# A change to a kernel

A Trainium2 kernel in raw Bass. Each change is traced through the code before it is run; then its result is given, and at the end why.

## The inputs

From the reference program:

~~~python
kernel_name = 'mk_prb_d1_jaxref_r4_b98e42'
~~~

The reference program's inputs, by name, type and shape:

~~~text
L0_attn_x: float32 [1, 4096, 256]
L0_attn_in_proj_w: float32 [1024, 256]
L0_attn_conv_w: float32 [512, 1, 4]
L0_attn_conv_b: float32 [512]
L0_attn_x_proj_w: float32 [48, 512]
L0_attn_dt_proj_w: float32 [512, 16]
L0_attn_dt_proj_b: float32 [512]
L0_attn_A_log: float32 [512, 16]
L0_attn_D_param: float32 [512]
L0_attn_out_proj_w: float32 [256, 512]
L0_ffn_wqkv: float32 [2, 256, 1536]
L0_ffn_q_scale: float32 [2, 64]
L0_ffn_k_scale: float32 [2, 64]
L0_ffn_wo: float32 [2, 512, 256]
L0_ffn_ln_g: float32 [2, 256]
L0_ffn_ln_b: float32 [2, 256]
L0_ffn_w1: float32 [2, 256, 1364]
L0_ffn_b1: float32 [2, 1364]
L0_ffn_w2: float32 [2, 682, 256]
L0_ffn_b2: float32 [2, 256]
~~~

## The kernel

This version passes the check below. Parts that the changes do not touch are left out, as marked.

~~~python
import numpy as np
import concourse.bass as bass
from concourse import mybir
from contextlib import ExitStack
P = 128
TOKENS, D = 4096, 256
T = 512
CHUNKS = TOKENS // T
WIN = 128
NW = T // WIN
FT = D // P
INNER = 512
NJ = INNER // P
STATES = 16
TAPS = 4
# ... lines 16 to 21 left out
NH = -(-HID // P)
LAST = HID - (NH - 1) * P
LAYERS = 2
EPS = 1e-5
UNITS = STATES * NJ
GROUP = 2
# ... lines 28 to 34 stand in the diff
C_CB = C_CW + NJ * TAPS
C_DTB = C_CB + NJ
C_DP = C_DTB + NJ
C_LG = C_DP + NJ
C_LB = C_LG + LAYERS * FT
C_B1A = C_LB + LAYERS * FT
C_B1G = C_B1A + LAYERS * NH
NPAR = C_B1G + LAYERS * NH
PE_ORDER = """
# ... lines 44 to 60 stand in the diff
s(0,1) pT(0,0) s(0,2) turn(q,1) conv(0) turn(k,1) pT(0,1) s(0,3) conv(1) o(0,0) conv(2) pT(0,2) s(1,0)
o(0,1) conv(3) start(0) start(1) pT(0,3) s(1,1) o(0,2) pT(1,0) o(0,3) turn(q,2) s(1,2) pT(1,1) dt(0)
dt(1) dt(2) dt(3) turn(k,2) o(1,0) s(1,3) pT(1,2) o(1,1) dtmax u scan wo(0) scan s(2,0) scan pT(1,3)
s(2,1) o(1,2) scan scan turn(q,3) pT(2,0) o(1,3) s(2,2) scan scan pT(2,1) o(2,0) s(2,3) pT(2,2)
turn(k,3) wo(1) scan o(2,1) stats(0) scan hn(0) s(3,0) scan scan scan pT(2,3) o(2,2) h(0,0) h(0,1) scan
scan h(0,2) h(0,3) scan h(0,4) h(0,5) s(3,1) scan scan pT(3,0) w2(0) scan scan o(2,3) scan turn(q,4)
s(3,2) pT(3,1) scan turn(k,4) o(3,0) scan s(3,3) pT(3,2) o(3,1) scan wo(2) scan s(4,0) pT(3,3) scan
s(4,1) o(3,2) scan scan turn(q,5) pT(4,0) s(4,2) o(3,3) pT(4,1) scan scan s(4,3) o(4,0) scan pT(4,2)
turn(k,5) wo(3) scan o(4,1) stats(1) scan hn(1) scan s(5,0) pT(4,3) scan scan h(1,0) scan h(1,1) scan
h(1,2) o(4,2) h(1,3) scan h(1,4) scan h(1,5) scan scan s(5,1) w2(1) pT(5,0) o(4,3) scan scan scan s(5,2)
turn(q,6) scan turn(k,6) scan pT(5,1) o(5,0) s(5,3) scan pT(5,2) o(5,1) wo(4) scan s(6,0) scan pT(5,3)
o(5,2) s(6,1) scan scan pT(6,0) o(5,3) turn(q,7) s(6,2) scan scan turn(k,7) pT(6,1) wo(5) o(6,0) s(6,3)
pT(6,2) o(6,1) stats(2) scan hn(2) scan s(7,0) pT(6,3) scan scan h(2,0) h(2,1) h(2,2) o(6,2) scan scan
h(2,3) h(2,4) h(2,5) scan s(7,1) pT(7,0) w2(2) scan s(7,2) o(6,3) scan pT(7,1) scan s(7,3) o(7,0)
pT(7,2) scan wo(6) scan scan scan o(7,1) pT(7,3) o(7,2) +norm(0) +xn(0) skip gate o(7,3) +turn(q,0)
+turn(k,0) branch(0) wo(7) stats(3) hn(3) branch(1) h(3,0) +s(0,0) h(3,1) h(3,2) h(3,3) +norm(1) h(3,4)
h(3,5) w2(3) +xn(1)
"""
ACT_ORDER = """
s(0,1) xnT(1) q(1) pT(0,0) s(0,2) in(0) k(1) in(1) pT(0,1) in(2) s(0,3) in(3) heads(1) pT(0,2) s(1,0)
pT(0,3) silu s(1,1) xdbl q(2) pT(1,0) v(1) dt(0) dt(1) s(1,2) pT(1,1) dt(2) dt(3) k(2) oT(0) softplus
s(1,3) pT(1,2) dA dA dA heads(2) dA dA s(2,0) pT(1,3) q(3) s(2,1) pT(2,0) v(2) dA dA s(2,2) oT(1)
pT(2,1) dA k(3) s(2,3) pT(2,2) dA dA heads(3) s(3,0) hT(0) dA pT(2,3) dA dA h(0,0) h(0,1) dA h(0,2)
h(0,3) dA h(0,4) h(0,5) dA s(3,1) dA dA dA x2T(0) pT(3,0) q(4) v(3) dA dA k(4) dA dA s(3,2) pT(3,1)
oT(2) dA s(3,3) pT(3,2) heads(4) dA s(4,0) pT(3,3) dA s(4,1) q(5) pT(4,0) dA dA dA dA v(4) s(4,2) oT(3)
pT(4,1) k(5) dA dA s(4,3) pT(4,2) heads(5) hT(1) dA dA dA dA s(5,0) h(1,0) h(1,1) h(1,2) dA dA h(1,3)
h(1,4) h(1,5) dA dA pT(4,3) dA s(5,1) pT(5,0) dA dA x2T(1) q(6) oT(4) v(5) dA s(5,2) k(6) dA dA dA dA
pT(5,1) s(5,3) pT(5,2) dA heads(6) dA s(6,0) pT(5,3) s(6,1) pT(6,0) q(7) v(6) dA dA oT(5) dA s(6,2) k(7)
pT(6,1) s(6,3) pT(6,2) heads(7) dA dA dA hT(2) s(7,0) pT(6,3) dA h(2,0) h(2,1) h(2,2) dA h(2,3) h(2,4)
h(2,5) dA dA s(7,1) dA dA dA pT(7,0) v(7) s(7,2) pT(7,1) dA oT(6) s(7,3) z(0) z(1) pT(7,2) z(2) pT(7,3)
+xnT(0) z(3) +q(0) +k(0) oT(7) +v(0) hT(3) +heads(0) h(3,0) h(3,1) h(3,2) +s(0,0) h(3,3) h(3,4) h(3,5)
"""
POOL_ORDER = """
halo q(1) turn(q,1) turn(k,1) q(2) silu scan turn(q,2) turn(k,2) scan scan q(3) turn(q,3) scan scan scan
scan turn(k,3) stats(0) scan q(4) scan scan scan scan scan scan scan scan scan scan scan scan turn(q,4)
turn(k,4) scan scan scan scan q(5) scan scan scan scan scan turn(q,5) turn(k,5) scan scan stats(1) scan
scan scan scan scan scan scan q(6) scan scan scan scan scan turn(q,6) scan turn(k,6) scan scan scan scan
scan scan scan q(7) turn(q,7) turn(k,7) stats(2) scan scan outer(0) scan scan scan scan scan scan scan
scan scan scan +norm(0) carry +q(0) scan scan +turn(q,0) +turn(k,0) stats(3) outer(1) +norm(1) scan scan
"""
SP_ORDER = """
k(1) xdbl k(2) wo(0) q(3) scan scan k(3) scan scan scan scan scan scan wo(1) scan scan scan v(3) scan
# ... lines 103 to 109 stand in the diff
    for word in order.split():
        name, _, args = word.lstrip("+").rstrip(")").partition("(")
        out.append((int(word[0] == "+"), name, *(int(a) if a.isdigit() else a for a in args.split(",") if a)))
    return out
def build(nc, io):
# ... lines 115 to 117 left out
    ctx = ExitStack()
    def sb(name, shape, dt=f32):
        return ctx.enter_context(nc.sbuf_tensor(name, shape, dt))
    inw = sb("inw", [P, FT, 2 * INNER])
    xpw = sb("xpw", [P, NJ, XROWS])
    dtw = sb("dtw", [XROWS, INNER])
    outw = sb("outw", [P, NJ, D])
    wo = sb("wo", [P, LAYERS, NJ, D])
    w1 = sb("w1", [P, LAYERS, FT, 2 * HID])
    w2 = sb("w2", [P, LAYERS, NH, D])
    par = sb("par", [P, NPAR])
    qks = sb("qks", [P, LAYERS, 4, DH])
    ident = sb("ident", [P, P])
# ... lines 131 to 136 left out
    xtok = sb("xtok", [P, NW, D])
    tab = sb("tab", [P, 2, 4, DH])
    bc = sb("bc", [P, 2, GROUP, 2, T])
    xnT = sb("xnT", [P, FT, 1 + T])
    xin = sb("xin", [P, NJ, TAPS - 1 + T])
    halo = sb("halo", [P, NJ, TAPS - 1])
    xconv = sb("xconv", [P, NJ, T])
    dt_sb = sb("dt_sb", [P, NJ, T])
    xdbl = sb("xdbl", [XROWS, T])
    dA = sb("dA", [P, DA_RING, T])
    hb = sb("hb", [P, H_RING, T])
    state = sb("state", [P, UNITS])
    X = sb("X", [P, NW, D])
    stats = sb("stats", [P, NW, 2, 6])
    mv = sb("mv", [P, NW, 2])
    rstd = sb("rstd", [P, NW])
    x2T = sb("x2T", [P, FT, 1 + T])
# ... lines 154 to 165 left out
    pT = sb("pT", [P, 2, 4, WIN])
    o_sb = sb("o_sb", [P, HEADS * DH])
    oT = sb("oT", [P, NJ, WIN])
    sh = sb("sh", [P, LAYERS, NW, P])
    stats2 = sb("stats2", [P, 2, 2, 6])
    mv2 = sb("mv2", [P, 2, 2])
    rstd2 = sb("rstd2", [P, 2])
    hn = sb("hn", [P, 2, D])
# ... lines 174 to 189 stand in the diff
    mask0_ready = Signal("mask0_ready", 1)
    tab_loaded = [Signal(f"tab_loaded{s}", D16 * LAYERS * NW // 2) for s in range(2)]
    wqkv_loaded = [Signal(f"w{c}_loaded", D16 * LAYERS) for c in "qkv"]
    bc_stored = Signal("bc_stored", D16)
    bc_loaded = [Signal(f"bc_loaded{s}", D16 * NGROUPS // 2) for s in range(2)]
    shifted = [Signal(f"shifted{w}", D16 * LAYERS) for w in range(NW)]
    carried = [Signal(f"carried{w}", D16 * LAYERS) for w in range(NW)]
    out_stored = [Signal(f"out_stored{h}", D16) for h in range(2)]
    stats_ready = Signal("stats_ready", NW)
    mv_ready = Signal("mv_ready", NW)
    eps_added = Signal("eps_added", 2)
    rstd_ready = Signal("rstd_ready", 2)
    xn_ready = Signal("xn_ready", NW)
    x0_ready = Signal("x0_ready", NW)
    full = [ctx.enter_context(nc.semaphore(f"bank_full{b}")) for b in range(BANKS)]
# ... lines 205 to 209 left out
    conv_step = Signal("conv_step", NJ * (TAPS - 1))
# ... lines 211 to 213 left out
    dtmin_ready = Signal("dtmin_ready", NJ)
    dtexp_ready = Signal("dtexp_ready", NJ)
    dtlog_ready = Signal("dtlog_ready", NJ)
    dt_ready = Signal("dt_ready", NJ)
    u_ready = Signal("u_ready", NJ)
    dA_ready = Signal("dA_ready", UNITS)
    dBx_ready = Signal("dBx_ready", SUMS)
# ... lines 221 to 228 stand in the diff
    branch_added = Signal("branch_added", 2)
    outer_added = Signal("outer_added", 2)
    xnT_carried = Signal("xnT_carried", 1)
    x2T_carried = Signal("x2T_carried", 1)
    NA = LAYERS * NW
# ... lines 234 to 263 left out
    consts_loaded = ctx.enter_context(nc.semaphore("consts_loaded"))
    weights_loaded = ctx.enter_context(nc.semaphore("weights_loaded"))
    memory_set = ctx.enter_context(nc.semaphore("memory_set"))
    casts_done = ctx.enter_context(nc.semaphore("casts_done"))
    a_exp = ctx.enter_context(nc.semaphore("a_exp"))
    a_ready = ctx.enter_context(nc.semaphore("a_ready"))
# ... lines 270 to 273 left out
    for later, stage, *n in stages_of(PE_ORDER):
        if stage == "xnT":
            group(("xnT", n[0]), (xnT_ready, n[0] + 1))
# ... lines 277 to 286 left out
        elif stage == "heads":
# ... lines 288 to 295 left out
        elif stage == "oT":
            group(("oT", n[0]), (oT_ready, n[0] + 1))
        elif stage == "wo":
            group(("wo", n[0]), (x1_ready, n[0] + 1))
        elif stage == "hT":
            group(("hT", n[0]), (hT_ready, FT * (n[0] + 1)))
        elif stage == "h":
            group(("h", *n), (hid_ready, n[0] * NH + n[1] + 1))
        elif stage == "w2":
            group(("w2", n[0]), (x2_ready, n[0] + 1))
        elif stage == "x2T":
            group(("x2T", n[0]), (x2T_ready, n[0] + 1))
# ... lines 308 to 313 left out
    at = {group_: n for n, group_ in enumerate(passes)}
    def bank(it, name):
        return ring[at[it, name] % BANKS]
    def freed(it, name):
        n = at[it, name] - BANKS
        if n < 0:
            return memory_set, N_SET
        before, reader = passes[n]
        sig, count = emptied[reader]
        return sig.at(before, count)
    def done(it, name):
        return full[at[it, name] % BANKS], 1
    def filled(it, name):
        if (it, name) not in at:
# ... lines 328 to 333 stand in the diff
    def heads_of(p):
        first = 4 * (p // 2) + p % 2
        return first, first + 2
    def run_pass(order, of_chunk, c):
# ... lines 338 to 340 left out
    block = ctx.enter_context(nc.Block())
    def prime(eng, signals):
        for s in signals:
            eng.sem_inc(s.sem, s.per_chunk)
# ... lines 345 to 351 stand in the diff
        sp.dma_start(hb[:, 0, :], io["mask"]).then_inc(consts_loaded, D16)
        sp.dma_start(hb[:, 1, 0:2 * WIN], io["mask0"]).then_inc(consts_loaded, D16)
        def stages(it):
            def load_x(h):
                sp.wait_ge(*outer_added.at(it, h - 1))
                sp.sem_inc(passed, 1)
                rows = io["x"][bass.ds(it * T + h * 2 * WIN, 2 * WIN), :]
# ... lines 359 to 363 left out
            def load_wqkv(l, i):
                sp.wait_ge(*filled(it, ("qkv"[i], NW - 1 if l else NA - 1)))
                sp.sem_inc(passed, 1)
                sp.dma_start(wqkv[:, :, i * 512:(i + 1) * 512], io["wqkv"][:, l, :, i * 512:(i + 1) * 512])\
                  .then_inc(wqkv_loaded[i].sem, D16)
            def load_tab(a):
                sp.wait_ge(*tabs_ready.at(it, a - 1))
                sp.sem_inc(passed, 1)
                sp.dma_start(tab[:, a % 2, :, :],
                             io["tab"][bass.ds(it * T + (a % NW) * WIN, WIN), :, :])\
                  .then_inc(tab_loaded[a % 2].sem, D16)
            def load_bc(g):
                sp.wait_ge(*hC_ready.at(it, (g - 1) * NJ))
                sp.sem_inc(passed, 1)
                rows = 2 * GROUP
# ... lines 379 to 381 left out
            def shift(l, w):
                a = l * NW + w
                sp.wait_ge(*x1_ready.at(it, a + 1))
                sp.sem_inc(passed, 1)
                sp.wait_ge(*hn_ready.at(it, hn_reads(l, w)))
                sp.sem_inc(passed, 1)
                sp.dma_start(sh[1:P, l, w, :], X[0:P - 1, w, P:D]).then_inc(shifted[w].sem, D16)
                sp.wait_ge(*hn_ready.at(it, hn_carry(l, w)))
                sp.sem_inc(passed, 1)
                sp.dma_start(sh[0:1, l, (w + 1) % NW, :], X[P - 1:P, w, P:D]).then_inc(carried[w].sem, D16)
            def hn_reads(l, w):
                return 4 * (l * 2 + w // 2) + 4 - hn_ready.per_chunk
            def hn_carry(l, w):
                if w == NW - 1:
                    return 4 * (l * 2) + 4
                return hn_reads(l, w + 1)
            def store_bc():
                sp.wait_ge(*xdbl_ready.at(it, 1))
                sp.sem_inc(passed, 1)
                sp.wait_ge(*bc_loaded[0].at(it, 0))
                sp.sem_inc(passed, 1)
                sp.wait_ge(*bc_loaded[1].at(it, 0))
                sp.sem_inc(passed, 1)
                sp.dma_start(scratch, xdbl[0:2 * STATES, :]).then_inc(bc_stored.sem, D16)
                sp.wait_ge(*bc_stored.at(it, D16))
                sp.sem_inc(passed, 1)
# ... lines 408 to 410 left out
            def scan_step():
                scans[0] += 1
                g, rest = divmod(scans[0] - 2, GROUP * NJ)
                if rest == 0 and 0 < g < NGROUPS - 1:
                    load_bc(g + 1)
            def projected(i, a):
                if i == 1 and 1 <= a < NA - 1:
# ... lines 418 to 423 stand in the diff
                    sp.sem_inc(passed, 1)
                else:
                    sp.wait_ge(*x2_ready.at(it, NF))
                    sp.sem_inc(passed, 1)
                rows = io["out"][bass.ds(it * T + h * 2 * WIN, 2 * WIN), :]
                sp.dma_start(rows.rearrange("(w p) d -> p w d", p=P), X[:, 2 * h:2 * h + 2, :])\
# ... lines 430 to 436 stand in the diff
            sp.dma_start(wqkv[:, :, i * 512:(i + 1) * 512], io["wqkv"][:, 0, :, i * 512:(i + 1) * 512])\
              .then_inc(wqkv_loaded[i].sem, D16)
        for dst, src in [(inw, io["inw"]), (xpw, io["xpw"]), (wo, io["wo"]), (w1, io["w1"]), (w2, io["w2"]),
                         (outw, io["outw"])]:
            sp.dma_start(dst[tuple(slice(None) for _ in dst.shape)], src).then_inc(weights_loaded, D16)
        sp.dma_start(dtw[2 * STATES:XROWS, :], io["dtw"]).then_inc(weights_loaded, D16)
        sp.wait_ge(memory_set, N_SET)
        for c in range(0, CHUNKS):
            run_pass(SP_ORDER, of_chunk, c)
        sp.wait_ge(*out_stored[0].at(CHUNKS - 1, D16))
        sp.wait_ge(*out_stored[1].at(CHUNKS - 1, D16))
# ... lines 448 to 454 stand in the diff
                    x2_ready])
        dve.wait_ge(consts_loaded, N_CONST * D16)
        dve.wait_ge(memory_set, N_SET)
        dve.tensor_copy(mask[:, :, :], hb[:, 0, :].rearrange("p (s k) -> p s k", s=2)).then_inc(casts_done, 1)
        dve.tensor_copy(mask0[:, :], hb[:, 1, 0:2 * WIN]).then_inc(casts_done, 1)
        dve.tensor_copy(identb[:, :], ident[:, :]).then_inc(casts_done, 1)
        dve.wait_ge(casts_done, 3)
        def stages(it):
            def u_of(j):
                return xin[:, j, TAPS - 1:]
            def dBx(m):
                g, j, _ = unit(2 * m)
                if m % NJ == 0:
                    dve.wait_ge(*bc_loaded[g % 2].at(it, D16 * (g // 2 + 1)))
# ... lines 469 to 474 stand in the diff
                dve.tensor_tensor(hb[:, slot:slot + 2, :], u_pair, bc[:, g % 2, :, 0, :], ALU.mult)\
                   .then_inc(dBx_ready.sem, 1)
            def scan(k):
                dve.wait_ge(*dA_ready.at(it, k + 1))
                dve.wait_ge(*dBx_ready.at(it, k // 2 + 1))
                dve.wait_ge(*state_saved.at(it, k + 1 - UNITS))
                dve.tensor_tensor_scan(hb[:, k % H_RING, :], dA[:, k % DA_RING, :], hb[:, k % H_RING, :],
                                       state[:, k:k + 1], ALU.mult, ALU.add).then_inc(h_ready.sem, 1)
            def hC(m):
                g, _, _ = unit(2 * m)
                dve.wait_ge(*h_ready.at(it, 2 * m + 2))
# ... lines 486 to 504 stand in the diff
                        hC(k // 2 - 1)
                    at_unit[0] += 1
            def norm(h):
                dve.wait_ge(*x_loaded[h].at(it, D16))
                for w in (2 * h, 2 * h + 1):
                    dve.wait_ge(*mv_ready.at(it, w + 1 - NW))
                    dve.bn_stats(stats[:, w, 0, :], xtok[:, w, :]).then_inc(stats_ready.sem, 1)
                for w in (2 * h, 2 * h + 1):
                    dve.wait_ge(*stats_ready.at(it, w + 1))
                    dve.wait_ge(*xn_ready.at(it, w + 1 - NW))
                    dve.wait_ge(*x0_ready.at(it, w + 1 - NW))
                    dve.sem_inc(passed, 1)
                    dve.bn_aggr(mv[:, w, :], stats[:, w, 0, :]).then_inc(mv_ready.sem, 1)
            def normalized(out, w):
                return dve.tensor_scalar(out, xtok[:, w, :], mv[:, w, 0:1], rstd[:, w:w + 1], ALU.subtract, ALU.mult)
            def xn(h):
                dve.wait_ge(*rstd_ready.at(it, h + 1))
                dve.wait_ge(*hid_ready.at(it - 1, NH * (NF - 1 + h)))
                for w in (2 * h, 2 * h + 1):
                    if h == 0:
                        dve.wait_ge(*filled(it - 1, ("hT", NF - 2)))
                    else:
                        dve.wait_ge(*filled(it - 1, ("hT", NF - 1)))
                    normalized(hn[:, w % 2, :], w).then_inc(xn_ready.sem, 1)
            def start(h):
                dve.wait_ge(*rstd_ready.at(it, h + 1))
                dve.wait_ge(*out_stored[h].at(it, 0))
                for w in (2 * h, 2 * h + 1):
                    normalized(X[:, w, :], w).then_inc(x0_ready.sem, 1)
            def conv(j):
                dve.wait_ge(*tap0_ready.at(it, j + 1))
                for k in range(1, TAPS):
                    if k > 1:
                        dve.wait_ge(*conv_step.at(it, j * (TAPS - 1) + k - 1))
                    dve.scalar_tensor_tensor(xconv[:, j, :], xin[:, j, k:k + T],
                                             par[:, C_CW + j * TAPS + k:C_CW + j * TAPS + k + 1],
# ... lines 541 to 547 stand in the diff
                    dve.wait_ge(*dtlog_ready.at(it, j + 1))
                    dve.tensor_tensor(dt_sb[:, j, :], dt_sb[:, j, :], dA[:, j, :], ALU.max)\
                       .then_inc(dt_ready.sem, 1)
            def u():
                dve.wait_ge(*halo_saved.at(it, 1))
                for j in range(NJ):
                    dve.wait_ge(*dt_ready.at(it, j + 1))
                    dve.wait_ge(*xconv_ready.at(it, j + 1))
                    dve.tensor_tensor(u_of(j), dt_sb[:, j, :], xconv[:, j, :], ALU.mult).then_inc(u_ready.sem, 1)
            def rotate(name, a):
# ... lines 558 to 561 left out
                dve.tensor_reduce(ssum[:, i * HEADS:(i + 1) * HEADS], sq[:, i, :].rearrange("p (h d) -> p h d", d=DH),
                                  AX.X, ALU.add).then_inc(ssum_ready.sem, 1)
# ... lines 564 to 571 left out
                dve.tensor_tensor(out[:, :, 0:DH // 2], src[:, :, DH // 2:DH], lo, ALU.mult)
                dve.tensor_tensor(out[:, :, DH // 2:DH], src[:, :, 0:DH // 2], hi, ALU.mult)\
                   .then_inc(sine_ready.sem, 1)
                dve.wait_ge(*ssum_ready.at(it, n + 1))
                dve.tensor_tensor(sq[:, i, :].rearrange("p (h d) -> p h d", d=DH), src, cos, ALU.mult)\
# ... lines 577 to 588 left out
            def head_out(a, p):
# ... lines 590 to 592 left out
                if p == 0:
                    dve.wait_ge(*filled(it if a else it - 1, ("oT", (a - 1) % NA)))
# ... lines 595 to 599 left out
            def add_attention(a):
                l, w = divmod(a, NW)
                dve.wait_ge(*filled(it, ("wo", a)))
                if l:
                    dve.wait_ge(*x2_ready.at(it, w // 2 + 1))
                else:
                    dve.wait_ge(*x0_ready.at(it, w + 1))
                dve.tensor_tensor(X[:, w, :], bank(it, ("wo", a))[:, 0:D], X[:, w, :], ALU.add)\
                   .then_inc(x1_ready.sem, 1)
            def shifted_stats(f):
                l, half = divmod(f, 2)
                for v in range(2):
                    w = 2 * half + v
                    dve.wait_ge(*x1_ready.at(it, l * NW + w + 1))
# ... lines 614 to 616 left out
                    dve.wait_ge(*carried[(w - 1) % NW].at(it, D16 * (l + 1) - (0 if w else D16 * LAYERS)))
                    dve.bn_stats(stats2[:, v, 1, :], sh[:, l, w, :]).then_inc(stats2_ready.sem, 1)
                for v in range(2):
                    dve.wait_ge(*stats2_ready.at(it, 4 * f + 2 * v + 2))
                    dve.wait_ge(*hn_ready.at(it, 4 * f))
                    dve.sem_inc(passed, 1)
                    dve.bn_aggr(mv2[:, v, :], stats2[:, v, :, :].rearrange("p a b -> p (a b)"))\
                       .then_inc(mv2_ready.sem, 1)
            def normalize(f):
# ... lines 626 to 628 left out
                if f == NF - 1:
                    dve.wait_ge(*filled(it + 1, ("xnT", 0)))
                elif f == 0:
                    dve.wait_ge(*filled(it, ("xnT", 1)))
                for v in range(2):
                    w = 2 * half + v
                    for ft, src in ((0, X[:, w, 0:P]), (1, sh[:, l, w, :])):
                        dve.tensor_scalar(hn[:, v, ft * P:(ft + 1) * P], src, mv2[:, v, 0:1], rstd2[:, v:v + 1],
                                          ALU.subtract, ALU.mult).then_inc(hn_ready.sem, 1)
            def hidden(f, i):
# ... lines 639 to 643 left out
                dve.scalar_tensor_tensor(hid[0:rows, i, :], bank(it, ("h", f, i))[0:rows, 0:2 * WIN],
                                         par[0:rows, b1a:b1a + 1], gel[0:rows, i % 2, :], ALU.add, ALU.mult)\
                   .then_inc(hid_ready.sem, 1)
            def add_feed(f):
                l, half = divmod(f, 2)
                dve.wait_ge(*filled(it, ("w2", f)))
                for w in (2 * half, 2 * half + 1):
                    dve.wait_ge(*shifted[w].at(it, D16 * (l + 1)))
                    dve.wait_ge(*carried[w].at(it, D16 * (l + 1)))
# ... lines 653 to 655 left out
                if f == NF - 1:
                    dve.wait_ge(*branch_added.at(it, 2))
                dve.tensor_tensor(X[:, 2 * half:2 * half + 2, :],
                                  bank(it, ("w2", f))[:, :].rearrange("p (w d) -> p w d", w=2),
# ... lines 660 to 668 stand in the diff
                    dve.wait_ge(*silu_ready.at(it, j + 1))
                    dve.tensor_tensor(xconv[:, j, :], xconv[:, j, :], dt_sb[:, j, :], ALU.mult).then_inc(gated.sem, 1)
            def add_mamba(h):
                if h == 0:
# ... lines 673 to 676 left out
                dve.tensor_tensor(X[:, 2 * h:2 * h + 2, :], bank(it, ("out", h))[:, :].rearrange("p (w d) -> p w d", w=2),
                                  X[:, 2 * h:2 * h + 2, :], ALU.add).then_inc(branch_added.sem, 1)
            return {"norm": norm, "xn": xn, "start": start, "conv": conv, "dt": clip, "dtmax": softplus,
                    "u": u, "scan": fill,
                    "turn": rotate, "s": row_max, "pT": invert, "o": head_out,
                    "wo": add_attention, "stats": shifted_stats, "hn": normalize, "h": hidden, "w2": add_feed,
# ... lines 683 to 687 left out
    def _(act):
        prime(act, [xnT_ready, xin_ready, tap0_ready, xconv_ready, xdbl_ready, dtv_ready, dtexp_ready,
# ... lines 690 to 697 left out
        def stages(it):
            at_unit = [0]
            def fill(count=1):
                for _ in range(count):
                    k = at_unit[0]
                    g, j, i = unit(k)
# ... lines 704 to 713 stand in the diff
            def xnT_out(h):
                act.wait_ge(*xnT_carried.at(it, 0))
                act.wait_ge(*filled(it, ("xnT", h)))
                act.activation(xnT[:, :, 1 + h * 256:1 + (h + 1) * 256],
                               bank(it, ("xnT", h))[:, :].rearrange("p (f t) -> p f t", f=FT), ACT.Copy)\
                   .then_inc(xnT_ready.sem, 1)
            def conv_input(j):
                if j == 0:
                    act.wait_ge(*halo_ready.at(it, 1))
                    act.wait_ge(*hC_ready.at(it, 0))
# ... lines 724 to 727 left out
                act.activation(xconv[:, j, :], xin[:, j, 0:T], ACT.Identity,
                               bias=par[:, C_CB + j:C_CB + j + 1],
                               scale=par[:, C_CW + j * TAPS:C_CW + j * TAPS + 1]).then_inc(tap0_ready.sem, 1)
            def silu():
                for j in range(NJ):
                    act.wait_ge(*conv_step.at(it, (j + 1) * (TAPS - 1)))
# ... lines 734 to 743 left out
            def softplus():
                for j in range(NJ):
                    act.wait_ge(*dtmin_ready.at(it, j + 1))
                    act.activation(dA[:, j, :], dA[:, j, :], ACT.Exp).then_inc(dtexp_ready.sem, 1)
                for j in range(NJ):
                    act.wait_ge(*dtexp_ready.at(it, j + 1))
                    act.activation(dA[:, j, :], dA[:, j, :], ACT.Ln, bias=1.0).then_inc(dtlog_ready.sem, 1)
# ... lines 751 to 755 left out
            def heads_out(a):
                l, w = divmod(a, NW)
# ... lines 758 to 783 left out
            def oT_out(a):
                act.wait_ge(*filled(it, ("oT", a)))
                act.activation(oT[:, :, :], bank(it, ("oT", a))[:, :].rearrange("p (a t) -> p a t", a=NJ), ACT.Copy)\
                   .then_inc(oT_ready.sem, 1)
            def hT_out(f):
                l = f // 2
                act.wait_ge(*filled(it, ("hT", f)))
                for ft in range(FT):
                    act.activation(hT[:, ft, :], bank(it, ("hT", f))[:, ft * 256:(ft + 1) * 256], ACT.Identity,
# ... lines 793 to 803 left out
            def x2T_out(half):
                act.wait_ge(*filled(it, ("x2T", half)))
                act.wait_ge(*x2T_carried.at(it, 0))
                act.activation(x2T[:, :, 1 + half * 256:1 + (half + 1) * 256],
                               bank(it, ("x2T", half))[:, :].rearrange("p (f t) -> p f t", f=FT), ACT.Copy)\
                   .then_inc(x2T_ready.sem, 1)
            def z_gate(j):
                act.wait_ge(*dA_ready.at(it, UNITS))
                act.wait_ge(*filled(it, ("z", j)))
                act.activation(dt_sb[:, j, :], bank(it, ("z", j))[:, :], ACT.Silu).then_inc(silu_ready.sem, 1)
            return {"xnT": xnT_out, "in": conv_input, "silu": silu, "xdbl": xdbl_out, "dt": dt_out,
                    "softplus": softplus, "q": lambda a: square(0, "q", a), "k": lambda a: square(1, "k", a),
                    "heads": heads_out, "v": v_out, "s": exps, "pT": pT_out, "oT": oT_out, "hT": hT_out,
                    "h": gelu, "x2T": x2T_out, "z": z_gate, "dA": fill}
# ... lines 818 to 821 left out
    def _(pool):
        for t in (xnT, x2T, state, halo, V, kT, sh):
            pool.memset(t[tuple(slice(None) for _ in t.shape)], 0.0).then_inc(memory_set, 1)
        pool.memset(powers[:, :], -0.5).then_inc(memory_set, 1)
        pool.memset(hid[:, :, :], 1.0).then_inc(memory_set, 1)
        prime(pool, [eps_added, rstd_ready, halo_ready, halo_saved, state_saved, outer_added,
# ... lines 828 to 831 left out
        def stages(it):
            at_unit = [0]
            def fill(count=1):
                for _ in range(count):
                    k = at_unit[0] - 1
                    if k >= 0:
# ... lines 838 to 844 stand in the diff
                pool.sem_inc(passed, 1)
                pool.tensor_copy(xin[:, :, 0:TAPS - 1], halo[:, :, :]).then_inc(halo_ready.sem, 1)
            def rstd_of_x(h):
                part = slice(2 * h, 2 * h + 2)
                pool.wait_ge(*mv_ready.at(it, 2 * h + 2))
                pool.wait_ge(*xn_ready.at(it, 2 * h + 2 - NW))
                pool.wait_ge(*x0_ready.at(it, 2 * h + 2 - NW))
                pool.sem_inc(passed, 1)
                pool.tensor_scalar(rstd[:, part], mv[:, part, 1], EPS, None, ALU.add).then_inc(eps_added.sem, 1)
                pool.wait_ge(*eps_added.at(it, h + 1))
                pool.sem_inc(passed, 1)
                pool.tensor_tensor(rstd[:, part], rstd[:, part], powers[:, 0:2], ALU.pow).then_inc(rstd_ready.sem, 1)
            def save_halo():
                pool.wait_ge(*xin_ready.at(it, NJ))
                pool.wait_ge(*halo_ready.at(it, 1))
                pool.sem_inc(passed, 1)
                pool.tensor_copy(halo[:, :, :], xin[:, :, T:T + TAPS - 1]).then_inc(halo_saved.sem, 1)
            def scale_tables(a):
                pool.wait_ge(*tab_loaded[a % 2].at(it, D16 * (a // 2 + 1)))
                pool.wait_ge(*rotary_ready.at(it, 2 * a))
                pool.sem_inc(passed, 1)
                pool.tensor_tensor(tabs[:, :, :], tab[:, a % 2, :, :], qks[:, a // NW, :, :], ALU.mult)\
                    .then_inc(tabs_ready.sem, 1)
            def scale_heads(name, a):
# ... lines 869 to 872 left out
                pool.sem_inc(passed, 1)
                pool.tensor_scalar(rnorm[:, part], ssum[:, part], 1e-24, None, ALU.max).then_inc(ssum_clipped.sem, 1)
                pool.wait_ge(*ssum_clipped.at(it, n + 1))
                pool.sem_inc(passed, 1)
# ... lines 877 to 879 left out
                pool.sem_inc(passed, 1)
                pool.tensor_tensor(rot[:, i, :], rot[:, i, :], sq[:, i, :], ALU.add).then_inc(rot_ready.sem, 1)
                pool.wait_ge(*rot_ready.at(it, n + 1))
                pool.wait_ge(*rnorm_ready.at(it, n + 1))
                pool.sem_inc(passed, 1)
                r = rot[:, i, :].rearrange("p (h d) -> p h d", d=DH)
                pool.tensor_tensor(r, r, rnorm[:, part].unsqueeze(2).to_broadcast([P, HEADS, DH]), ALU.mult)\
                    .then_inc(normed.sem, 1)
            def rstd_of(f):
                pool.wait_ge(*mv2_ready.at(it, 2 * f + 2))
                pool.wait_ge(*hn_ready.at(it, 4 * f))
                pool.sem_inc(passed, 1)
                pool.tensor_scalar(rstd2[:, :], mv2[:, :, 1], EPS, None, ALU.add).then_inc(eps2_added.sem, 1)
                pool.wait_ge(*eps2_added.at(it, f + 1))
                pool.sem_inc(passed, 1)
                pool.tensor_tensor(rstd2[:, :], rstd2[:, :], powers[:, 0:2], ALU.pow).then_inc(rstd2_ready.sem, 1)
            def add_outer(h):
                pool.wait_ge(*hn_ready.at(it, 4 * (NF - 2 + h) + 4))
                for w in (2 * h, 2 * h + 1):
                    pool.wait_ge(*shifted[w].at(it, D16 * LAYERS))
                    pool.wait_ge(*carried[w].at(it, D16 * LAYERS))
                pool.sem_inc(passed, 1)
                pool.tensor_tensor(X[:, 2 * h:2 * h + 2, :], X[:, 2 * h:2 * h + 2, :], xtok[:, 2 * h:2 * h + 2, :],
                                   ALU.add).then_inc(outer_added.sem, 1)
            def carry():
                pool.wait_ge(*filled(it, ("z", NJ - 1)))
                pool.sem_inc(passed, 1)
                pool.tensor_copy(xnT[:, 1, 0:1], xnT[:, 1, T:T + 1]).then_inc(xnT_carried.sem, 1)
                pool.wait_ge(*filled(it, ("v", NA - 1)))
                pool.sem_inc(passed, 1)
                pool.tensor_copy(x2T[:, 1, 0:1], x2T[:, 1, T:T + 1]).then_inc(x2T_carried.sem, 1)
                pool.wait_ge(*probs_ready.at(it, HEADS * (NW + 1)))
                pool.sem_inc(passed, 1)
                pool.tensor_copy(mask0[:, :], mask[:, 0, :]).then_inc(mask0_ready.sem, 1)
            def keep_state():
                if at_unit[0] <= UNITS:
                    fill()
            return {"halo": load_halo, "norm": rstd_of_x, "silu": save_halo, "q": scale_tables,
                    "turn": scale_heads, "stats": rstd_of, "scan": keep_state, "outer": add_outer,
                    "carry": carry}
        of_chunk = [stages(c) for c in range(CHUNKS)]
        for c in range(-1, CHUNKS):
# ... lines 922 to 943 stand in the diff
                m.then_inc(*done(it, name))
            def blocks_of(t, first):
                return [t[:, first + v, ft * P:(ft + 1) * P] for ft in range(FT) for v in range(2)]
            def flip_xn(h):
                pe.wait_ge(*xn_ready.at(it, 2 * h + 2))
                pe.wait_ge(*freed(it, ("xnT", h)))
                flip(("xnT", h), blocks_of(hn, 0))
            def in_proj(name, j, col):
                pe.wait_ge(*freed(it, (name, j)))
                pe.wait_ge(*xnT_ready.at(it, 2))
                for ft in range(FT):
                    m = pe.matmul(bank(it, (name, j))[:, :], inw[:, ft, col:col + P], xnT[:, ft, 1:1 + T],
                                  start=(ft == 0), stop=(ft == FT - 1))
                m.then_inc(*done(it, (name, j)))
# ... lines 958 to 969 left out
            def project(i, a):
                l, w = divmod(a, NW)
# ... lines 972 to 978 left out
                for ft in range(FT):
                    off = w * WIN + (1 - ft)
                    m = pe.matmul(bank(it, name)[:, :], (x2T if l else xnT)[:, ft, off:off + WIN],
                                  wqkv[:, ft, i * 512:(i + 1) * 512], start=(ft == 0), stop=(ft == FT - 1))
                m.then_inc(*done(it, name))
            def heads(a):
                for i, name in ((1, "kT"), (0, "qT")):
                    pe.wait_ge(*normed.at(it, 2 * a + i + 1))
                    pe.wait_ge(*freed(it, (name, a)))
                    flip((name, a), [rot[:, i, p * P:(p + 1) * P] for p in range(PAIRS)])
            def scores(a, p):
                l, w = divmod(a, NW)
# ... lines 991 to 1020 left out
            def flip_out(a):
                pe.wait_ge(*o_ready.at(it, (a + 1) * PAIRS))
                pe.wait_ge(*freed(it, ("oT", a)))
                flip(("oT", a), [o_sb[:, k * P:(k + 1) * P] for k in range(NJ)])
            def attention_out(a):
                pe.wait_ge(*oT_ready.at(it, a + 1))
                pe.wait_ge(*freed(it, ("wo", a)))
                for k in range(NJ):
                    m = pe.matmul(bank(it, ("wo", a))[:, 0:D], oT[:, k, :], wo[:, a // NW, k, :],
                                  start=(k == 0), stop=(k == NJ - 1))
                m.then_inc(*done(it, ("wo", a)))
            def flip_hn(f):
                pe.wait_ge(*hn_ready.at(it, 4 * f + 4))
                pe.wait_ge(*freed(it, ("hT", f)))
                flip(("hT", f), blocks_of(hn, 0))
            def hidden(f, i):
# ... lines 1037 to 1039 left out
                for part in range(2):
                    for ft in range(FT):
                        col = part * HID + i * P
                        m = pe.matmul(bank(it, ("h", f, i))[0:rows, part * 256:(part + 1) * 256],
                                      w1[:, f // 2, ft, col:col + rows], hT[:, ft, :], start=(ft == 0), stop=(ft == FT - 1))
                m.then_inc(*done(it, ("h", f, i)))
            def feed_out(f):
                pe.wait_ge(*freed(it, ("w2", f)))
                for v in range(2):
                    for i in range(NH):
# ... lines 1050 to 1052 left out
                        m = pe.matmul(bank(it, ("w2", f))[:, v * D:(v + 1) * D], hid[0:rows, i, v * WIN:(v + 1) * WIN],
                                      w2[0:rows, f // 2, i, :], start=(i == 0), stop=(i == NH - 1))
                m.then_inc(*done(it, ("w2", f)))
            def flip_x2(half):
                pe.wait_ge(*x2_ready.at(it, half + 1))
                pe.wait_ge(*freed(it, ("x2T", half)))
                flip(("x2T", half), blocks_of(X, 2 * half))
            def out_proj(h):
# ... lines 1061 to 1065 left out
                                      xconv[:, j, (2 * h + v) * WIN:(2 * h + v + 1) * WIN], outw[:, j, :],
                                      start=(j == 0), stop=(j == NJ - 1))
                m.then_inc(*done(it, ("out", h)))
            return {"xnT": flip_xn, "in": lambda j: in_proj("xin", j, j * P), "xdbl": x_dbl, "dt": dt_proj,
# ... lines 1070 to 1076 stand in the diff
        for c in range(0, CHUNKS):
            run_pass(PE_ORDER, of_chunk, c)
    ctx.close()
N_CONST, N_WEIGHTS, N_SET = 5, 7, 9
def constants():
# ... lines 1082 to 1084 left out
    t = np.arange(TOKENS + T, dtype=f)
# ... lines 1086 to 1102 left out
    return {"tab": np.ascontiguousarray(tab.astype(f)), "mask": mask, "mask0": mask0, "ident": eye}
def kernel(L0_attn_x, L0_attn_in_proj_w, L0_attn_conv_w, L0_attn_conv_b, L0_attn_x_proj_w, L0_attn_dt_proj_w,
# ... lines 1105 to 1113 left out
    ssm = xp[RANK:].reshape(2, STATES, INNER).transpose(1, 0, 2).reshape(2 * STATES, INNER)
# ... lines 1115 to 1121 left out
    def cols(a, n):
        return np.asarray(a).reshape(n, P).T
    par = np.concatenate([
        tiles(L0_attn_A_log, NJ).reshape(P, -1),
        tiles(np.asarray(L0_attn_conv_w).reshape(INNER, TAPS), NJ).reshape(P, -1),
# ... lines 1127 to 1153 left out
~~~

## The check

Each version is built for the chip and then run in the instruction-level simulator with its race detector on. The run must end, and the outputs must be finite and agree with the reference within bounds. A version can fail by a data race, a semaphore race, a deadlock, NaN or inf, wrong values, a read of memory that it has not written, or a refusal by the build. The simulator fills memory that was never written with NaN and refuses most reads of bytes that still belong to an earlier tile.

## Change 1, to the kernel above

~~~diff
--- before.py
+++ after.py
@@ -28,7 +28,7 @@
 NGROUPS = STATES // GROUP
 DA_RING, H_RING = 6, 4
 SUMS = UNITS // GROUP
-BANKS = 4
+BANKS = 8
 NEG = -1e30
 C_ALOG = 0
 C_CW = C_ALOG + NJ * STATES
@@ -44,17 +44,17 @@
 s(0,1) xnT(1) pT(0,0) q(1) s(0,2) in(0) in(1) pT(0,1) k(1) in(2) s(0,3) in(3) o(0,0) pT(0,2) heads(1)
 s(1,0) pT(0,3) o(0,1) o(0,2) s(1,1) o(0,3) xdbl pT(1,0) q(2) dt(0) v(1) dt(1) s(1,2) pT(1,1) dt(2) dt(3)
 k(2) oT(0) o(1,0) s(1,3) o(1,1) pT(1,2) wo(0) heads(2) s(2,0) pT(1,3) o(1,2) s(2,1) pT(2,0) q(3) v(2)
-sum o(1,3) s(2,2) oT(1) pT(2,1) s(2,3) o(2,0) k(3) wo(1) o(2,1) sum pT(2,2) heads(3) s(3,0) pT(2,3) sum
-hT(0) o(2,2) h(0,0) h(0,1) sum h(0,2) h(0,3) h(0,4) h(0,5) sum s(3,1) w2(0) sum x2T(0) pT(3,0) o(2,3)
-v(3) q(4) sum s(3,2) k(4) sum pT(3,1) sum o(3,0) oT(2) s(3,3) o(3,1) wo(2) pT(3,2) heads(4) sum s(4,0)
-pT(3,3) s(4,1) pT(4,0) o(3,2) v(4) q(5) sum sum s(4,2) o(3,3) pT(4,1) oT(3) o(4,0) s(4,3) k(5) sum
-pT(4,2) wo(3) o(4,1) heads(5) s(5,0) hT(1) sum sum h(1,0) h(1,1) h(1,2) sum h(1,3) o(4,2) h(1,4) sum
-pT(4,3) h(1,5) w2(1) s(5,1) pT(5,0) o(4,3) sum x2T(1) oT(4) v(5) q(6) s(5,2) sum k(6) sum sum pT(5,1)
-o(5,0) s(5,3) pT(5,2) wo(4) o(5,1) heads(6) sum s(6,0) o(5,2) pT(5,3) s(6,1) o(5,3) v(6) pT(6,0) q(7)
-sum sum s(6,2) oT(5) pT(6,1) k(7) o(6,0) s(6,3) wo(5) pT(6,2) o(6,1) heads(7) sum s(7,0) pT(6,3) hT(2)
-sum h(2,0) h(2,1) h(2,2) o(6,2) h(2,3) h(2,4) h(2,5) w2(2) s(7,1) sum o(6,3) pT(7,0) sum s(7,2) v(7)
-pT(7,1) sum o(7,0) s(7,3) oT(6) z(0) wo(6) z(1) o(7,1) pT(7,2) sum sum o(7,2) z(2) pT(7,3) z(3) +xnT(0)
-sum o(7,3) +q(0) +k(0) oT(7) out(0) wo(7) +v(0) out(1) hT(3) +heads(0) h(3,0) h(3,1) h(3,2) +s(0,0)
+ o(1,3) s(2,2) oT(1) pT(2,1) s(2,3) o(2,0) k(3) wo(1) o(2,1) pT(2,2) heads(3) s(3,0) pT(2,3)
+hT(0) o(2,2) h(0,0) h(0,1) h(0,2) h(0,3) h(0,4) h(0,5) s(3,1) w2(0) x2T(0) pT(3,0) o(2,3)
+v(3) q(4) s(3,2) k(4) pT(3,1) o(3,0) oT(2) s(3,3) o(3,1) wo(2) pT(3,2) heads(4) s(4,0)
+pT(3,3) s(4,1) pT(4,0) o(3,2) v(4) q(5) s(4,2) o(3,3) pT(4,1) oT(3) o(4,0) s(4,3) k(5)
+pT(4,2) wo(3) o(4,1) heads(5) s(5,0) hT(1) h(1,0) h(1,1) h(1,2) h(1,3) o(4,2) h(1,4)
+pT(4,3) h(1,5) w2(1) s(5,1) pT(5,0) o(4,3) x2T(1) oT(4) v(5) q(6) s(5,2) k(6) pT(5,1)
+o(5,0) s(5,3) pT(5,2) wo(4) o(5,1) heads(6) s(6,0) o(5,2) pT(5,3) s(6,1) o(5,3) v(6) pT(6,0) q(7)
+ s(6,2) oT(5) pT(6,1) k(7) o(6,0) s(6,3) wo(5) pT(6,2) o(6,1) heads(7) s(7,0) pT(6,3) hT(2)
+ h(2,0) h(2,1) h(2,2) o(6,2) h(2,3) h(2,4) h(2,5) w2(2) s(7,1) o(6,3) pT(7,0) s(7,2) v(7)
+pT(7,1) o(7,0) s(7,3) oT(6) z(0) wo(6) z(1) o(7,1) pT(7,2) o(7,2) z(2) pT(7,3) z(3) +xnT(0)
+ o(7,3) +q(0) +k(0) oT(7) out(0) wo(7) +v(0) out(1) hT(3) +heads(0) h(3,0) h(3,1) h(3,2) +s(0,0)
 h(3,3) h(3,4) h(3,5) w2(3)
 """
 DVE_ORDER = """
@@ -103,7 +103,7 @@
 scan scan scan scan scan scan scan scan scan k(4) scan scan scan scan scan scan wo(2) scan k(5) wo(3)
 scan scan scan k(6) scan scan scan scan scan scan scan scan scan scan scan scan scan scan scan wo(4)
 q(7) scan scan scan scan scan scan scan scan scan scan k(7) wo(5) v(7) wo(6) scan scan +x(0) wo(7) scan
-store(0) scan scan scan scan scan scan scan scan +x(1) store(1)
+y store(0) scan scan scan scan scan scan scan scan +x(1) store(1)
 """
 def stages_of(order):
     out = []
@@ -174,16 +174,17 @@
     hT = sb("hT", [P, FT, 2 * WIN])
     gel = hn
     hid = sb("hid", [P, NH, 2 * WIN])
+    ysum = nc.dram_tensor("ysum", [2, NJ, P, GROUP * T], f32, kind="Internal").ap()
     scratch = nc.dram_tensor("bc_rows", [2 * STATES, T], f32, kind="Internal").ap()
-    ybank = [ctx.enter_context(nc.psum_tensor(f"ysum{j}", [P, T], f32)) for j in range(NJ)]
     ring = [ctx.enter_context(nc.psum_tensor(f"ring{b}", [P, T], f32)) for b in range(BANKS)]
     class Signal:
-        def __init__(self, name, per_chunk):
+        def __init__(self, name, per_chunk, primed=1):
             self.sem = ctx.enter_context(nc.semaphore(name))
             self.per_chunk = per_chunk
+            self.primed = primed
         def at(self, chunk, count):
             assert -self.per_chunk < count <= self.per_chunk, (self.sem, count)
-            return self.sem, (chunk + 1) * self.per_chunk + count
+            return self.sem, (chunk + self.primed) * self.per_chunk + count
     passed = ctx.enter_context(nc.semaphore("passed"))
     D16 = 16
     x_loaded = [Signal(f"x_loaded{h}", D16) for h in range(2)]
@@ -221,8 +222,9 @@
     h_ready = Signal("h_ready", UNITS)
     state_saved = Signal("state_saved", UNITS)
     hC_ready = Signal("hC_ready", SUMS)
-    pair_added = Signal("pair_added", SUMS)
-    summed = Signal("summed", SUMS)
+    accumulated = [Signal(f"accumulated{j}", D16 * NGROUPS, primed=0) for j in range(NJ)]
+    y_loaded = [Signal(f"y_loaded{j}", D16) for j in range(NJ)]
+    y_added = Signal("y_added", NJ)
     silu_ready = Signal("silu_ready", NJ)
     skip_added = Signal("skip_added", NJ)
     gated = Signal("gated", NJ)
@@ -328,6 +330,8 @@
             return memory_set, N_SET
         n = at[it, name]
         return full[n % BANKS], n // BANKS + 1
+    def y_of(j):
+        return hb[:, 2 * j:2 * j + 2, :] if j < 2 else dA[:, 2 * j - 4:2 * j - 2, :]
     def unit(k):
         g, rest = divmod(k, GROUP * NJ)
         return g, rest // GROUP, rest % GROUP
@@ -345,7 +349,7 @@
     @block.sync
     def _(sp):
         prime(sp, [*x_loaded, *tab_loaded, *wqkv_loaded, bc_stored, *bc_loaded, *shifted,
-                   *carried, *out_stored])
+                   *carried, *out_stored, *y_loaded])
         early_ones = [(ident, io["ident"]), (par, io["par"]), (qks, io["qks"])]
         for dst, src in early_ones:
             sp.dma_start(dst[tuple(slice(None) for _ in dst.shape)], src).then_inc(consts_loaded, D16)
@@ -418,6 +422,22 @@
                     load_tab(a + 1)
                 if a % NW == NW - 1 and it * NA + a < CHUNKS * NA - 1:
                     load_wqkv(1 - a // NW, i)
+            def load_y():
+                for j in range(NJ):
+                    sp.wait_ge(*accumulated[j].at(it, D16 * NGROUPS))
+                    sp.sem_inc(passed, 1)
+                    if j >= 2:
+                        sp.wait_ge(*h_ready.at(it, UNITS))
+                    else:
+                        sp.wait_ge(*hC_ready.at(it, SUMS))
+                    sp.sem_inc(passed, 1)
+                    for jj in range(2, NJ):
+                        sp.wait_ge(*accumulated[jj].at(it, D16 * NGROUPS))
+                        sp.sem_inc(passed, 1)
+                    sp.wait_ge(*state_saved.at(it, UNITS))
+                    sp.sem_inc(passed, 1)
+                    sp.dma_start(y_of(j).rearrange("p n t -> p (n t)"), ysum[it % 2, j, :, :])\
+                      .then_inc(y_loaded[j].sem, D16)
             def store(h):
                 if h == 0:
                     sp.wait_ge(*branch_added.at(it, 1))
@@ -430,7 +450,7 @@
                   .then_inc(out_stored[h].sem, D16)
             return {"x": load_x, "xdbl": store_bc, "scan": scan_step, "q": lambda a: projected(0, a),
                     "k": lambda a: projected(1, a), "v": lambda a: projected(2, a),
-                    "wo": lambda a: shift(a // NW, a % NW), "store": store}
+                    "wo": lambda a: shift(a // NW, a % NW), "store": store, "y": load_y}
         of_chunk = [stages(c) for c in range(CHUNKS)]
         run_pass(SP_ORDER, of_chunk, -1)
         for i in range(3):
@@ -448,7 +468,7 @@
         sp.wait_ge(*bc_stored.at(CHUNKS - 1, D16))
     @block.vector
     def _(dve):
-        prime(dve, [pair_added, dtmin_ready, stats_ready, mv_ready, xn_ready, x0_ready, conv_step, dt_ready,
+        prime(dve, [y_added, dtmin_ready, stats_ready, mv_ready, xn_ready, x0_ready, conv_step, dt_ready,
                     u_ready, sine_ready, hn_ready, dBx_ready, h_ready,
                     hC_ready, skip_added, gated, branch_added, ssum_ready, rotary_ready,
                     nmax_ready, rinv_ready, o_ready, x1_ready, stats2_ready, mv2_ready, hid_ready,
@@ -469,6 +489,8 @@
                 if g == 0:
                     dve.wait_ge(*u_ready.at(it, j + 1))
                 dve.wait_ge(*hC_ready.at(it, m - 1))
+                if m < 2:
+                    dve.wait_ge(*skip_added.at(it, 0))
                 dve.wait_ge(*state_saved.at(it, 2 * m - 2))
                 slot = 2 * m % H_RING
                 u_pair = xin[:, j:j + 1, TAPS - 1:].to_broadcast([P, GROUP, T])
@@ -486,19 +508,12 @@
                 slot, out = 2 * m % H_RING, 2 * m % DA_RING
                 dve.tensor_tensor(dA[:, out:out + 2, :], hb[:, slot:slot + 2, :], bc[:, g % 2, :, 1, :],
                                   ALU.mult).then_inc(hC_ready.sem, 1)
-            def add_pair(m):
-                dve.wait_ge(*hC_ready.at(it, m + 1))
-                slot = (2 * m + 1) % DA_RING
-                dve.tensor_tensor(dA[:, slot, :], dA[:, 2 * m % DA_RING, :], dA[:, slot, :], ALU.add)\
-                   .then_inc(pair_added.sem, 1)
             at_unit = [0]
             def fill(count=1):
                 for _ in range(count):
                     k = at_unit[0]
                     if 0 <= k - 1 < UNITS:
                         scan(k - 1)
-                    if k % 2 == 0 and k >= 4:
-                        add_pair(k // 2 - 2)
                     if k % 2 == 0 and k < UNITS:
                         dBx(k // 2)
                     if k % 2 and 1 <= k // 2 <= SUMS:
@@ -541,7 +556,7 @@
                                              xconv[:, j, :], ALU.mult, ALU.add).then_inc(conv_step.sem, 1)
             def clip(j):
                 dve.wait_ge(*dtv_ready.at(it, j + 1))
-                dve.wait_ge(*summed.at(it, 0))
+                dve.wait_ge(*y_added.at(it, 0))
                 dve.tensor_scalar(dA[:, j, :], dt_sb[:, j, :], 40.0, None, ALU.min).then_inc(dtmin_ready.sem, 1)
             def softplus():
                 for j in range(NJ):
@@ -660,9 +675,13 @@
                                   X[:, 2 * half:2 * half + 2, :], ALU.add).then_inc(x2_ready.sem, 1)
             def skip():
                 for j in range(NJ):
-                    dve.wait_ge(*summed.at(it, SUMS - NJ + j + 1))
+                    dve.wait_ge(*y_loaded[j].at(it, D16))
+                    y = y_of(j)
+                    dve.tensor_tensor(y[:, 0, :], y[:, 0, :], y[:, 1, :], ALU.add).then_inc(y_added.sem, 1)
+                for j in range(NJ):
+                    dve.wait_ge(*y_added.at(it, j + 1))
                     dve.scalar_tensor_tensor(xconv[:, j, :], xconv[:, j, :], par[:, C_DP + j:C_DP + j + 1],
-                                             ybank[j][:, :], ALU.mult, ALU.add).then_inc(skip_added.sem, 1)
+                                             y_of(j)[:, 0, :], ALU.mult, ALU.add).then_inc(skip_added.sem, 1)
             def gate():
                 for j in range(NJ):
                     dve.wait_ge(*skip_added.at(it, j + 1))
@@ -704,10 +723,11 @@
                     n = g * GROUP + i
                     if g == 0:
                         act.wait_ge(*dt_ready.at(it, max(j, min(k, NJ - 1)) + 1))
-                    if i:
-                        act.wait_ge(*summed.at(it, (k - DA_RING) // 2 + 1))
+                    if k >= DA_RING:
+                        gb, jb, _ = unit(k - DA_RING)
+                        act.wait_ge(*accumulated[jb].at(it, D16 * (gb + 1)))
                     else:
-                        act.wait_ge(*pair_added.at(it, (k - DA_RING) // 2 + 1))
+                        act.wait_ge(*skip_added.at(it, 0))
                     act.activation(dA[:, k % DA_RING, :], dt_sb[:, j, :], ACT.Exp,
                                    scale=amat[:, j * STATES + n:j * STATES + n + 1]).then_inc(dA_ready.sem, 1)
                     at_unit[0] += 1
@@ -838,7 +858,24 @@
                         pool.wait_ge(*h_ready.at(it, k + 1))
                         pool.sem_inc(passed, 1)
                         pool.tensor_copy(state[:, k:k + 1], hb[:, k % H_RING, T - 1:T]).then_inc(state_saved.sem, 1)
+                    if k % 2 and k >= 3:
+                        accumulate(k // 2 - 1)
+                    if k == UNITS - 1:
+                        accumulate(SUMS - 1)
                     at_unit[0] += 1
+            def accumulate(m):
+                g, j, _ = unit(2 * m)
+                out = 2 * m % DA_RING
+                pool.wait_ge(*hC_ready.at(it, m + 1))
+                pool.sem_inc(passed, 1)
+                if g:
+                    pool.wait_ge(*accumulated[j].at(it, D16 * g))
+                    pool.sem_inc(passed, 1)
+                else:
+                    pool.wait_ge(*y_loaded[j].at(it - 1, 0))
+                    pool.sem_inc(passed, 1)
+                pool.dma_start(ysum[it % 2, j, :, :], dA[:, out:out + 2, :].rearrange("p n t -> p (n t)"),
+                               accum_op=ALU.add if g else ALU.bypass).then_inc(accumulated[j].sem, D16)
             def load_halo():
                 pool.wait_ge(*halo_saved.at(it, 0))
                 pool.wait_ge(*hC_ready.at(it, 0))
@@ -922,22 +959,10 @@
             run_pass(POOL_ORDER, of_chunk, c)
     @block.tensor
     def _(pe):
-        prime(pe, [summed])
         pe.wait_ge(consts_loaded, N_CONST * D16)
         pe.wait_ge(memory_set, N_SET)
         pe.wait_ge(casts_done, 3)
         def stages(it):
-            at_unit = [0]
-            def fill(count=1):
-                for _ in range(count):
-                    m = at_unit[0]
-                    g, j, _ = unit(2 * m)
-                    pe.wait_ge(*pair_added.at(it, m + 1))
-                    if g == 0:
-                        pe.wait_ge(*skip_added.at(it, j + 1 - NJ))
-                    pe.matmul(ybank[j][:, :], ident[:, :], dA[:, (2 * m + 1) % DA_RING, :], start=(g == 0),
-                              stop=(g == NGROUPS - 1)).then_inc(summed.sem, 1)
-                    at_unit[0] += 1
             def flip(name, src):
                 for b, block_ in enumerate(src):
                     m = pe.transpose(bank(it, name)[:, b * P:(b + 1) * P], block_, ident[:, :])
@@ -1070,7 +1095,7 @@
                     "q": lambda a: project(0, a), "k": lambda a: project(1, a), "v": lambda a: project(2, a),
                     "heads": heads, "s": scores, "pT": flip_probs, "o": head_out, "oT": flip_out,
                     "wo": attention_out, "hT": flip_hn, "h": hidden, "w2": feed_out, "x2T": flip_x2,
-                    "z": lambda j: in_proj("z", j, INNER + j * P), "out": out_proj, "sum": fill}
+                    "z": lambda j: in_proj("z", j, INNER + j * P), "out": out_proj}
         of_chunk = [stages(c) for c in range(CHUNKS)]
         run_pass(PE_ORDER, of_chunk, -1)
         pe.wait_ge(weights_loaded, N_WEIGHTS * D16)
~~~

### Trace

1. The diff, hunk by hunk.
- `BANKS` goes 4 to 8: the PSUM ring.
- `PE_ORDER` loses every `sum`.
- `SP_ORDER` gains `y` in front of `store(0)`.
- DRAM `ysum` [2, 4, 128, 1024] fp32 is added, and `ybank` (4 PSUM tensors) is removed. `Signal` gains `primed`.
- `pair_added` and `summed` go; `accumulated[j]`, `y_loaded[j]` and `y_added` come.
- `y_of(j)` maps to `hb` pairs (j<2) or `dA` slots 0-3 (j≥2).
- SP: `load_y`, plus `y_loaded` in the prime list.
- DVE: prime list, a wait in `dBx`, `add_pair` removed, `clip` wait changed, `skip` rewritten.
- ACT: the `dA` ring waits. Pool: `accumulate` with DMA `accum_op`. PE: `fill` and its prime removed.

2. PSUM space and ring. Before, 4 `ybank` + 4 `ring` tensors of [128, 512] fp32 took 8 banks of 2 KiB. Now 8 `ring` tensors take the same 8. `bank`, `freed`, `done` and `filled` all use `BANKS`, so `n % 8`, `n - 8` and `n // 8 + 1` agree. No SBUF tensor is added. Closed.

3. Legality of the new DMA. `pool.dma_start(ysum[...], dA[...], accum_op=...)` goes from SBUF to DRAM, fp32 to fp32, 1024 contiguous elements per partition on both sides. The Trainium skill (DMA: Bandwidth & Descriptors) ties accumulation during DMA to the GpSimd queue, which is the issuer here. With g = 0 the op is `bypass`, so each `ysum` plane is written before it is added to.

4. Does one accumulate overtake another on the same bytes? The same page warns that nothing holds the bytes between an accumulate's read and its write. For j, group g waits on `accumulated[j].at(it, D16 * g)`. With `primed=0` and per_chunk 16·8 = 128: chunk 0, g = 0 has no such wait, g = 1 waits for 16, g = 7 waits for 112; chunk 1, g = 1 waits for 144. One DMA per j is in flight, so each value needs the full sixteen. Ordered. `y_loaded[j].at(it - 1, 0)` gives 0 in chunk 0 and 16 in chunk 1, within the assertion.

5. Is the `dA` ring protected? UNITS = 64, SUMS = 32, and `hC(m)` writes slots 2m%6 and 2m%6+1. ACT unit k ≥ 6 waits for the accumulate of unit k−6. Unit 6: `unit(0)` gives g = 0, j = 0, so 16 of `accumulated[0]`. Unit 30: unit 24 gives g = 3, j = 0, so 64. Unit 63: unit 57 gives g = 7, j = 0, so 128. Each reuse follows the DMA that read the slot. Units 0-5 wait for `skip_added.at(it, 0)`, the end of the previous chunk's `skip`. Closed.

6. Does that ring wait lock the scan loop? Pool issues `accumulate(m)` at its k = 2m+3, after `h_ready` 2m+4, which needs ACT units up to 2m+3. The waiting unit is 2m+6, three later. `hC(m)` runs in DVE fill 2m+3, before `scan(2m+3)` in fill 2m+4. No cycle there. The last two, m = 30 and 31, come at pool k = 63. That is the 65th pool `scan`; the printed order has 64 before `carry` and four after, so it stands after `+norm(0) carry +q(0)`. `accumulate(31)` needs `hC_ready` 32, from DVE fill 65, and every DVE `scan` word stands before `+norm(0)`.

7. Does `carry` on Pool hold those two back in a cycle? It waits for PE's `z(3)`, for `v(7)` and for probabilities. PE's `z(3)` stands before `out(0)`, and ACT's `z(0)` waits for `dA_ready` 64, which step 5 ties to `accumulate(28)`, at pool k = 59, before `carry`. The printed lines show no return to `skip` on this path.

8. `skip` on DVE now opens with `dve.wait_ge(*y_loaded[j].at(it, D16))`. In chunk 0, with `y_loaded` primed to 16, it needs 32. The prime gives 16; the other 16 come only from the DMA in `load_y` on SP.

9. Where does SP reach `load_y`? The printed order ends `wo(5) v(7) wo(6) scan scan +x(0) wo(7) scan`, then `y store(0)`. `y` therefore follows `wo(7)` on the same instruction stream. `wo(7)` is `shift(1, 3)`, with a = 7, and begins `sp.wait_ge(*x1_ready.at(it, a + 1))`, that is `x1_ready.at(it, 8)`, before any DMA.

10. Who gives the eighth `x1_ready`? `add_attention(a)` on DVE is the only printed increment besides priming, one per window. The eighth is DVE's `wo(7)`. DVE's order reads `o(7,2) +norm(0) +xn(0) skip gate o(7,3) +turn(q,0) +turn(k,0) branch(0) wo(7)`. So `wo(7)` stands after `skip`.

11. Could something break that ring? Each engine has its own instruction stream, and an SP `wait_ge` stops the SP stream, so `y` cannot be taken ahead of `wo(7)`. `run_pass` is left out, but its orders are printed and neither `skip`, `y` nor either `wo(7)` bears a `+`, so all four belong to the same chunk. The `Signal("x1_ready", …)` line is left out too; `freed` and `shift` count it to a + 1 with a up to 7, so 8 per chunk. Before the change `skip` waited on PE's `summed`, which passed through no SP stage; the change puts SP in that path.
   The cycle: DVE `skip` waits for SP `y`; SP `y` stands behind `wo(7)`, which waits for DVE `wo(7)`; that stands behind `skip`.

12. Remaining places. `load_y` writes `hb` and `dA` after `hC_ready` 32, `h_ready` 64, `state_saved` 64 and the accumulates for j = 2 and 3; for j = 0 and 1 it waits on their own `accumulated`. `dA` slots 0-3 are last read by the accumulates for m = 30 (slots 0-1) and m = 31 (slots 2-3), j = 2 and 3, which it waits for. `clip` waits for `y_added.at(it, 0)`. These accesses are ordered, but in chunk 0 the writes of `load_y` are never reached.

13. Weighing. No build refusal, race or uninitialised read was found in the printed lines that run before the stop. The cycle in step 11 holds on every schedule, in the first chunk, at the first `skip`. The forecast is a hang.

Verdict before the run: it deadlocks (chance of passing: 4 in 100).

### Result

The version deadlocked.

~~~text
DeadlockException: Deadlock detected!
simulate(): machine quiescent with 14 timeline(s) still parked — deadlock:
  Core 0: DVE waits for SP, SP waits for DVE.
  Core 0: DVE is stuck at I-2869 (TensorTensor, kernel.py:680): y_loaded0 (Sem159) is 16 and must be >= 32. SP I-256 (DMACopy, kernel.py:439) would add 16, but comes 10 instructions after I-239, where SP is stuck; 7 more instructions would add to it.
  Core 0: SP is stuck at I-239 (EventSemaphore, just before kernel.py:392): x1_ready (Sem189) is 15 and must be >= 16. DVE I-2924 (TensorTensor, kernel.py:62
~~~

## Trying a fix

Step 11 found this cycle. DVE's `y_loaded0`, 16 of 32, is the skip wait; SP's `x1_ready`, 15 of 16, is the `wo(7)` wait. The message is cut at its last line. The repair must put `y` before `wo(7)`, yet after `+x(0)`, which Pool's `+norm(0)` needs before its last accumulates.

~~~diff
--- before.py
+++ after.py
@@ -103,6 +103,6 @@
 scan scan scan scan scan scan scan scan scan k(4) scan scan scan scan scan scan wo(2) scan k(5) wo(3)
 scan scan scan k(6) scan scan scan scan scan scan scan scan scan scan scan scan scan scan scan wo(4)
-q(7) scan scan scan scan scan scan scan scan scan scan k(7) wo(5) v(7) wo(6) scan scan +x(0) wo(7) scan
-y store(0) scan scan scan scan scan scan scan scan +x(1) store(1)
+q(7) scan scan scan scan scan scan scan scan scan scan k(7) wo(5) v(7) wo(6) scan scan +x(0) y wo(7) scan
+store(0) scan scan scan scan scan scan scan scan +x(1) store(1)
 """
 def stages_of(order):
~~~

SP now issues the `y` loads before it waits for `x1_ready` 16, so `skip` can finish and DVE can reach `wo(7)`. The last `load_bc` falls at SP scan 50, before `k(7)`, so `y` starves no scan. The new risk is that Pool's last accumulates stand behind `carry` and `+q(0)`, whose table load is likely in `+x(0)`. A race in the reused `hb` and `dA` slots could also have been hidden. The printed waits appear to cover both. Chance of passing: 80 in 100.

The patched version passed the check.

The run confirms that the patch cures the deadlock: with `y` after `+x(0)` and before `wo(7)`, all chunks end with values in bounds. It does not test a chip, on which the patched version was not run. The accumulating DMAs stay. Given up is SP's freedom to issue the shift of `wo(7)` before the `y` loads, but DVE's `wo(7)` stands behind `skip` anyway. The forecast guessed at left-out lines for the table load.

## Why change 1 failed

The rule comes from the code: a stream stopped at `wait_ge` issues nothing behind it, so a DMA that another engine waits for has to stand in front of every wait that is met only after that other engine has passed its own wait for the DMA. Before the change `skip` waited for PE's `summed`; the SP loads on which that rested were all issued before `wo(7)`.

A chip would hang too (not run): each engine has its own instruction stream, and the Trainium skill's page on debugging hangs names an unsatisfiable set of semaphore waits as a cause.

The trace in hindsight. The forecast of a hang was right, for the real cause. Steps 8 to 11 decided it.

One clause of step 11 is false: `summed`, "which passed through no SP stage". `summed` followed `pair_added`, hence `hC` and `dBx`, and `dBx` waits for `bc_loaded`, which SP's `load_bc` fills from its `scan` words. The true difference is position: those loads were issued before `wo(7)`, while `y` came after it. The cycle stands.

Step 6 miscounts the Pool order: 63 `scan` words stand before `carry`, not 64. The 65th still stands after it, so the conclusion of that step holds.

Step 11 also inferred the count of 8 for `x1_ready`, whose line is left out; the message bears it out. The patched version settles the doubts of steps 6 and 7 for the simulator, since the accumulates after `carry` complete there. It also reaches the accesses that step 12 judged ordered, and the race detector reported nothing.

To carry over. When a change makes one engine wait for a DMA issued from another engine's fixed order list, check that no stage in front of that DMA on the issuing stream waits for something that can happen only after the first engine has passed its new wait, whether that engine does it itself or another engine does it in turn.
